# Shortening the start-up path: a shorter expm1 polynomial, coefficient scalings moved to ScalarE, and the first group's left factor moved from GpSimd to VectorE

A Trainium2 kernel in raw Bass, reviewed for correctness before it was run.

## The reference

~~~python
import numpy as np
import jax
import jax.numpy as jnp
def _softmax(x, axis=-1):
    return jax.nn.softmax(x, axis=axis)
def _gelu(x):
    return jax.nn.gelu(x, approximate=True)
def _silu(x):
    return jax.nn.silu(x)
def _sigmoid(x):
    return jax.nn.sigmoid(x)
def _layernorm(x, axis=-1, eps=1e-05):
    m = jnp.mean(x, axis=axis, keepdims=True)
    v = jnp.var(x, axis=axis, keepdims=True)
    return (x - m) / jnp.sqrt(v + eps)
def _scatter_add(tgt, idx, src, axis=0):
    return tgt.at[idx].add(src)
def _segment_sum(src, seg, n):
    return jax.ops.segment_sum(src, seg, n)
kernel_name = 'mk_cond_resid_d2_seqx_r4_3362b5'
def setup_inputs(seed: int=0):
    np.random.seed(seed)
    _w = jnp.asarray
    def _rec_inputs():
        import jax
        import jax.numpy as jnp
        _rk = jax.random.key(seed)
        x = -0.0003929 + 0.9999 * jax.random.normal(jax.random.fold_in(_rk, 1), (32, 64, 1024), jnp.float32)
        _lenS = 64 - jax.random.randint(jax.random.fold_in(_rk, 7), (32,), 0, max(1, 64 // 4) + 1, jnp.int32)
        _lenS2 = 64 - jax.random.randint(jax.random.fold_in(_rk, 8), (32,), 0, max(1, 64 // 4) + 1, jnp.int32)
        itok_B_8_3872 = jax.random.randint(jax.random.fold_in(_rk, 11), (32,), 8, 3873, jnp.int32)
        itok_B_3_7 = jax.random.randint(jax.random.fold_in(_rk, 12), (32,), 3, 8, jnp.int32)
        return (x, itok_B_8_3872, itok_B_3_7)
    x, itok_B_8_3872, itok_B_3_7 = _rec_inputs()
    def _L0_cond_setup():
        import math
        import jax, jax.numpy as jnp
        import numpy as np
        H, N, B, L = (64, 64, 16, 1024)
        DT_MIN, DT_MAX = (0.001, 0.1)
        def _get_kernel(log_dt, C, log_A_real, A_imag, length):
            Cc = C[..., 0] + 1j * C[..., 1]
            dt = jnp.exp(log_dt)
            A = -jnp.exp(log_A_real) + 1j * A_imag
            dtA = A * dt[:, None]
            P = dtA[:, :, None] * jnp.arange(length, dtype=jnp.float32)
            Cs = Cc * (jnp.exp(dtA) - 1.0) / A
            K = 2.0 * jnp.einsum('hn,hnl->hl', Cs, jnp.exp(P)).real
            return K
        key = jax.random.key(seed)
        ks = jax.random.split(key, 6)
        u = jax.random.normal(ks[0], (B, H, L), dtype=jnp.float32)
        length = jax.random.randint(ks[1], (B,), 0, L)
        log_dt = jax.random.uniform(ks[2], (H,), dtype=jnp.float32) * (math.log(DT_MAX) - math.log(DT_MIN)) + math.log(DT_MIN)
        C = jax.random.normal(ks[3], (H, N, 2), dtype=jnp.float32)
        log_A_real = jnp.log(0.5 * jnp.ones((H, N), dtype=jnp.float32))
        A_imag = math.pi * jnp.broadcast_to(jnp.arange(N, dtype=jnp.float32), (H, N))
        D = jax.random.normal(ks[4], (H,), dtype=jnp.float32)
        return {'u': u, 'length': length, 'log_dt': log_dt, 'C': C, 'log_A_real': log_A_real, 'A_imag': A_imag, 'D': D}
    _L0_cond_all = _L0_cond_setup()
    _L0_cond_in = {k: v for k, v in _L0_cond_all.items() if k in ('log_dt', 'C', 'log_A_real', 'A_imag', 'D')}
    del _L0_cond_all
    def _L1_cond_setup():
        import jax, jax.numpy as jnp
        import numpy as np
        MAX_LORAS, OUT, IN = (8, 1024, 1024)
        B, S = (4, 512)
        key = jax.random.key(seed)
        k1, k2, k3 = jax.random.split(key, 3)
        x = jax.random.normal(k1, (B, S, IN), dtype=jnp.float32)
        weight = jax.random.normal(k2, (MAX_LORAS, OUT, IN), dtype=jnp.float32) * 0.02
        adapter_ids = jax.random.randint(k3, (B,), 0, MAX_LORAS, dtype=jnp.int32)
        return {'x': x, 'weight': weight, 'adapter_ids': adapter_ids}
    _L1_cond_all = _L1_cond_setup()
    _L1_cond_in = {k: v for k, v in _L1_cond_all.items() if k in ('weight',)}
    del _L1_cond_all
    return {'x': x, 'itok_B_8_3872': itok_B_8_3872, 'itok_B_3_7': itok_B_3_7, 'L0_cond_log_dt': _L0_cond_in['log_dt'], 'L0_cond_C': _L0_cond_in['C'], 'L0_cond_log_A_real': _L0_cond_in['log_A_real'], 'L0_cond_A_imag': _L0_cond_in['A_imag'], 'L0_cond_D': _L0_cond_in['D'], 'L1_cond_weight': _L1_cond_in['weight']}
def reference(x, itok_B_8_3872, itok_B_3_7, L0_cond_log_dt, L0_cond_C, L0_cond_log_A_real, L0_cond_A_imag, L0_cond_D, L1_cond_weight):
    import jax
    import jax.numpy as jnp
    def _L0_cond_ref(u, length, log_dt, C, log_A_real, A_imag, D):
        import math
        import jax, jax.numpy as jnp
        import numpy as np
        H, N, B, L = (64, 64, 16, 1024)
        DT_MIN, DT_MAX = (0.001, 0.1)
        def _get_kernel(log_dt, C, log_A_real, A_imag, length):
            Cc = C[..., 0] + 1j * C[..., 1]
            dt = jnp.exp(log_dt)
            A = -jnp.exp(log_A_real) + 1j * A_imag
            dtA = A * dt[:, None]
            P = dtA[:, :, None] * jnp.arange(length, dtype=jnp.float32)
            Cs = Cc * (jnp.exp(dtA) - 1.0) / A
            K = 2.0 * jnp.einsum('hn,hnl->hl', Cs, jnp.exp(P)).real
            return K
        Bq, Hq, Lq = u.shape
        mask = (jnp.arange(Lq) < length[:, None]).astype(u.dtype)
        u_m = u * mask[:, None, :]
        kernel = _get_kernel(log_dt, C, log_A_real, A_imag, Lq)
        n = 2 * Lq
        k_f = jnp.fft.rfft(kernel, n=n)
        u_f = jnp.fft.rfft(u_m, n=n)
        y = jnp.fft.irfft(u_f * k_f, n=n)[..., :Lq]
        y = y + u_m * D[:, None]
        return y * mask[:, None, :]
    def _L1_cond_ref(x, weight, adapter_ids):
        import jax, jax.numpy as jnp
        import numpy as np
        MAX_LORAS, OUT, IN = (8, 1024, 1024)
        B, S = (4, 512)
        w = weight[adapter_ids]
        return jnp.einsum('bsi,boi->bso', x, w)
    x = x + _L0_cond_ref(x, itok_B_8_3872, L0_cond_log_dt, L0_cond_C, L0_cond_log_A_real, L0_cond_A_imag, L0_cond_D)
    x = x + _L1_cond_ref(x, L1_cond_weight, itok_B_3_7)
    return x
_drawn_inputs = setup_inputs
def setup_inputs(seed=0):
    import zlib
    import numpy as np
    out = dict(_drawn_inputs(seed))
    spreads = {'L0_cond_log_A_real': (-0.6931471824645996, 0.2)}
    factors = {}
    for name, (base, spread) in spreads.items():
        noise = np.random.default_rng([zlib.crc32(name.encode()), seed]).standard_normal(out[name].shape)
        drawn = base * np.exp(spread * noise) if base else spread * noise
        out[name] = jnp.asarray(drawn.astype(out[name].dtype))
    for name, factor in factors.items():
        out[name] = (out[name] * factor).astype(out[name].dtype)
    return out
~~~

## The kernel before

This version passed the check below.

Parts that the change does not touch are left out, as marked.

~~~python
import math
from contextlib import ExitStack
import concourse.bass as bass
from concourse import mybir
class Chain:
    def __init__(self, engine, semaphore):
        self.engine, self.semaphore, self.base, self.n = engine, semaphore, 0, 0
    def turn(self, base):
        self.base, self.n = base, 0
    def mark(self, instruction):
        self.n += 1
        instruction.then_inc(self.semaphore, 1)
    def link(self, instruction):
        self.mark(instruction)
        self.engine.wait_ge(self.semaphore, self.base + self.n)
def ssm_conv_then_adapter_kernel(nc, x_in, control_in, params_in, w_in, out):
    f32, f32r, f16, i32 = mybir.dt.float32, mybir.dt.float32r, mybir.dt.float16, mybir.dt.int32
    ALU = mybir.AluOpType
    ACT = mybir.ActivationFunctionType
    AX = mybir.AxisListType.X
    P = 128
    B, H, L = out.shape
    N = P // 2
    NA = w_in.shape[0]
    NB = L // P
    COL = NB * B
    GH = 8
    NG = H // GH
    NPAIR = GH // 2
    S = 32
    KROW = L + P
    COPIES = 32
    RUN = P // COPIES
    Q = 4
    CQ = NB // Q
    SLOTS = (B + NA) // 2
    SURE = B // 2
    POS = 2 * (SLOTS + 1)
    FIELDS = 8
    F_B0, F_B1, F_FIRST, F_ADAPTER, F_TWO, F_ACTIVE, F_NUMBER, F_ODD = range(FIELDS)
    WARM_START, WARM_SECOND, WARM_MIDDLE = 26, 16, 9
    PEEL = 4
    HALF = L // 2
    SCALED = 3
    INV_2PI = 1.0 / (2.0 * math.pi)
    TWO_PI_HI = 6.28125
    TWO_PI_LO = 2.0 * math.pi - TWO_PI_HI
    PI_BELOW = 3.141592
    TWO_PI = 2.0 * math.pi
    HALF_BELOW = PI_BELOW / TWO_PI
    LOG2E = 1.0 / math.log(2.0)
    LN2_HI = 0.693359375
    LN2_LO = math.log(2.0) - LN2_HI
    ctx = ExitStack()
    with ctx:
        def sem(name):
            return ctx.enter_context(nc.semaphore(name))
        def tile(where, name, shape, dt=f32):
            return where.enter_context(nc.sbuf_tensor(name, shape, dt))
        z = tile(ctx, "z", [P, H, COL])
        z_group = z[:, :, :].rearrange("p (g h) n -> p g (h n)", g=NG)
        z_pair = z[:, :, :].rearrange("p (k e) n -> p k e n", e=2)
        z_hcb = z[:, :, :].rearrange("p h (c b) -> p c h b", c=NB)
        mask = tile(ctx, "mask", [P, NB, B])
        ident = tile(ctx, "ident", [P, P])
        table = tile(ctx, "table", [1, (SLOTS + 1) * FIELDS], i32)
        late_slices = tile(ctx, "late_slices", [P, 2, NB, 2])
        w_hi = tile(ctx, "w_hi", [P, NB, L], f32r)
        with ExitStack() as early:
            skip_row = tile(early, "skip_row", [P, GH])
            k_scaled = tile(early, "k_scaled", [S, GH, S])
            ones = tile(early, "ones", [P, P])
# ... lines 73 to 77 left out
        with ExitStack() as early:
# ... lines 79 to 81 left out
            sine = tile(early, "sine", [P, 2, GH, S])
            factor = tile(early, "factor", [P, 2, GH, S])
            swapped = tile(early, "swapped", [P, GH, S])
            left = tile(early, "left", [P, GH, S])
            k_tile = tile(early, "k_tile", [S, GH, S, 2], f16)
            ctl = tile(early, "ctl", [P, 1024])
# ... lines 88 to 104 left out
        params = small_tile(6 * H)
        exponent = params[:, 0:2 * H]
        a_im, c_ri = params[:, 2 * H:3 * H], params[:, 3 * H:5 * H]
        c_re, c_im = c_ri[:, 0:H], c_ri[:, H:2 * H]
        d_row = params[:, 5 * H:6 * H]
        kint, scale2 = (scratch[:, 2 * i * H:2 * (i + 1) * H].bitcast(i32) for i in (0, 1))
        rest, expm, expd = (scratch[:, 2 * i * H:2 * (i + 1) * H] for i in (2, 3, 4))
        scale2f = scale2.bitcast(f32)
        dt_, ea = expd[:, 0:H], expd[:, H:2 * H]
        dre = small_tile(H)
        dre_clamped = small_tile(H)
        ang2 = small_tile(2 * H)
        dim = ang2[:, 0:H]
# ... lines 118 to 120 left out
        e_ri = small_tile(2 * H)
        c_over_a = ang2
        signed = c_ri
        turned = small_tile(2 * H)
        product = small_tile(2 * H)
        crossed = small_tile(2 * H)
        inverse = small_tile(H)
        alpha_beta = small_tile(2 * H)
        alpha, beta = alpha_beta[:, 0:H], alpha_beta[:, H:2 * H]
# ... lines 130 to 138 left out
        cols = small_tile(5)
        quarter, halfpi, sign, lowest, highest = (cols[:, i:i + 1] for i in range(5))
        corner = small_tile(S)
        t_iota = small_tile(NB)
# ... lines 143 to 169 left out
        banks = [ctx.enter_context(nc.psum_tensor(f"bank{i}", [P, 512], f32)) for i in range(8)]
# ... lines 171 to 175 left out
        k_row = nc.dram_tensor("k_row", [H, KROW], f32, kind="Internal")
        k_rows = k_row[:, P:KROW].rearrange("(g h) (a b) -> g a h b", g=NG, a=S)
        k_dram = nc.dram_tensor("k_padded", [H, COPIES, KROW], f32, kind="Internal")
# ... lines 179 to 190 left out
        sin2_ready = sem("sin2_ready")
        coef_ready = sem("coef_ready")
        least_ready, slots_placed = sem("least_ready"), sem("slots_placed")
        table_rows, table_ready = sem("table_rows"), sem("table_ready")
        angle_step = sem("angle_step")
        angle_ready, sine_ready = sem("angle_ready"), sem("sine_ready")
        factor_ready, swap_ready = sem("factor_ready"), sem("swap_ready")
        left_ready = sem("left_ready")
        skip_ready = sem("skip_ready")
        bound_ready, k_bound_summed = sem("bound_ready"), sem("k_bound_summed")
        x_sums_ready, x_bound_summed = sem("x_sums_ready"), sem("x_bound_summed")
        scale_step = sem("scale_step")
        x_scale_ready, x_hi_ready, x_lo_ready = sem("x_scale_ready"), sem("x_hi_ready"), sem("x_lo_ready")
        coef_scaled = sem("coef_scaled")
        k_made, k_scaled_ready = sem("k_made"), sem("k_scaled_ready")
        k_hi_ready, k_out = sem("k_hi_ready"), sem("k_out")
        k_stored, k_copied = sem("k_stored"), sem("k_copied")
        pair_copied = [sem(f"pair_copied{k}") for k in range(NPAIR)]
        zeros_ready, zeros_stored = sem("zeros_ready"), sem("zeros_stored")
        strip_in = [[sem(f"strip_in{k}_{e}") for e in range(2)] for k in range(NPAIR)]
        conv_done = sem("conv_done")
        masked = sem("masked")
        added, added_last = sem("added"), sem("added_last")
        late_hi_ready, late_lo_ready = sem("late_hi_ready"), sem("late_lo_ready")
        early_hi_ready, early_lo_ready = sem("early_hi_ready"), sem("early_lo_ready")
        raw_in = [sem(f"raw_in{q}") for q in range(Q)]
# ... lines 217 to 223 left out
        NCONST = 17
# ... lines 225 to 247 left out
        def _(sp):
# ... lines 249 to 257 left out
            def copy_rows(g):
                sp.wait_ge(k_stored, 16 * (g + 1))
                sp.dma_start(k_dram[g * GH:(g + 1) * GH].rearrange("h q n -> q h n"),
                             k_row[g * GH:(g + 1) * GH].unsqueeze(0).to_broadcast([COPIES, GH, KROW])
                             ).then_inc(k_copied, 16)
            def copy_rows_of_pair(g, k):
                sp.wait_ge(k_stored, 16 * (g + 1))
                h = g * GH + 2 * k
                sp.dma_start(k_dram[h:h + 2].rearrange("h q n -> q h n"),
                             k_row[h:h + 2].unsqueeze(0).to_broadcast([COPIES, 2, KROW])
                             ).then_inc(pair_copied[k], 16)
            def load_strips(g, k):
# ... lines 270 to 299 left out
            first_adapter = sp.value_load(least_adapter[0:1, 0:1], min_val=0, max_val=NA - 1)
            sp.wait_ge(factor_ready, NG)
            load_weights(0, first_adapter, 0)
            load_weights(0, first_adapter, 1)
# ... lines 304 to 339 left out
        def _(pool):
            chain = Chain(pool, pool_step)
            constant = Chain(pool, consts)
            constant.link(nc.gpsimd.memset(quarter[0:N, :], 0.25))
            constant.link(nc.gpsimd.memset(quarter[N:P, :], 0.0))
            constant.link(nc.gpsimd.memset(halfpi[0:N, :], math.pi / 2))
            constant.link(nc.gpsimd.memset(halfpi[N:P, :], 0.0))
            constant.link(nc.gpsimd.memset(sign[0:N, :], 2.0))
            constant.link(nc.gpsimd.memset(lowest[0:N, :], -HALF_BELOW - 0.25))
            constant.link(nc.gpsimd.memset(lowest[N:P, :], -HALF_BELOW))
            constant.link(nc.gpsimd.memset(highest[0:N, :], HALF_BELOW - 0.25))
            constant.link(nc.gpsimd.memset(highest[N:P, :], HALF_BELOW))
            constant.link(nc.gpsimd.memset(sign[N:P, :], -2.0))
            exact = dict(allow_small_or_imprecise_dtypes=True)
            constant.link(nc.gpsimd.iota(power[:, 0:S], [[S, S]], base=0, channel_multiplier=0, **exact))
# ... lines 355 to 359 left out
            constant.link(nc.gpsimd.memset(ones[:, :], 1.0))
            chain.link(nc.gpsimd.memset(corner, 0.0))
            chain.link(nc.gpsimd.memset(corner[0:1, 0:1], 1.0))
            chain.link(nc.gpsimd.memset(below, 1.0))
            chain.link(nc.gpsimd.affine_select(out=below, in_=below, compare_op=ALU.is_gt, fill=0.0,
                                               base=0, pattern=[[-1, B]], channel_multiplier=1))
            chain.link(nc.gpsimd.memset(ident[:, :], 1.0))
            chain.link(nc.gpsimd.affine_select(out=ident[:, :], in_=ident[:, :], compare_op=ALU.is_equal, fill=0.0,
                                               base=0, pattern=[[-1, P]], channel_multiplier=1))
            constant.link(nc.gpsimd.memset(values[:, 0:1], 1.0))
            pool.wait_ge(params_loaded, 16)
            chain.link(nc.gpsimd.memset(skip_row[:, :], 0.0))
            pool.wait_ge(coef_ready, 2)
            base = chain.n
            PER = 2
            def left_factor(g):
                chain.turn(base + PER * g)
                pool.wait_ge(factor_ready, g + 1)
                if not (isinstance(g, int) and g == 0):
                    pool.wait_ge(k_made, g)
                if isinstance(g, int) and g == 1:
                    pool.wait_ge(coef_scaled, 2)
                nc.gpsimd.tensor_copy(skip_row[0:1, :], d_row[0:1, bass.ds(g * GH, GH)]).then_inc(skip_ready, 1)
                chain.link(nc.gpsimd.tensor_tensor(left[:, :, :], factor[:, 0, :, :],
                                                   alpha[:, bass.ds(g * GH, GH)].unsqueeze(2).to_broadcast([P, GH, S]),
                                                   ALU.mult))
                pool.wait_ge(swap_ready, 2 * (g + 1))
                chain.link(nc.gpsimd.tensor_tensor(swapped[:, :, :], swapped[:, :, :],
                                                   beta[:, bass.ds(g * GH, GH)].unsqueeze(2).to_broadcast([P, GH, S]),
                                                   ALU.mult))
                nc.gpsimd.tensor_tensor(left[:, :, :], left[:, :, :], swapped[:, :, :], ALU.add).then_inc(left_ready, 1)
            def add_masked(g, pairs=range(NPAIR)):
                pool.wait_ge(x_loaded, g + 1)
                for k in pairs:
                    n = g * NPAIR + k
                    pool.wait_ge(masked, 2 * (n + 1))
                    nc.gpsimd.tensor_tensor(z_pair[:, bass.ds(n, 1)].rearrange("p o e n -> p (o e n)"),
                                            z_pair[:, bass.ds(n, 1)].rearrange("p o e n -> p (o e n)"),
                                            mid[:, k % 2, :, :].rearrange("p e n -> p (e n)"), ALU.add).then_inc(added, 1)
            left_factor(0)
            left_factor(1)
            left_factor(2)
            add_masked(0, [0, 1, 2])
            left_factor(3)
            with pool.Fori(1, NG - 3) as g:
                add_masked(g - 1, [3])
                add_masked(g, [0])
                left_factor(g + 3)
                add_masked(g, [1, 2])
            add_masked(NG - 4, [3])
            add_masked(NG - 3)
            def add_identity(s, quarters=range(Q)):
                for q in quarters:
                    pool.wait_ge(raw_in[q], 16 * (s + 1))
                    for c in range(CQ * q, CQ * (q + 1)):
                        diagonal = raw(q)[:, c - CQ * q, c * P:(c + 1) * P]
# ... lines 416 to 419 left out
            add_identity(0, [0])
            pool.wait_ge(late_lo_ready, 1)
            add_masked(NG - 1, [2])
            add_identity(0, [1, 2, 3])
            def slot(s):
                first = field(pool, s, F_FIRST, 1)
                with pool.If(first == 1):
                    add_identity(s)
                with pool.Else():
                    pool.wait_ge(diag_ready, NB * s)
                    pool.sem_inc(diag_ready, NB)
            pool.wait_ge(table_ready, 1)
            with pool.Fori(1, SLOTS) as s:
                slot(s)
        @block.scalar
        def _(act):
            def scaled_magnitudes(g):
                for h in range(g * GH, (g + 1) * GH):
                    last = nc.scalar.activation(mag[:, :, h, :], power.rearrange("p (e s) -> p e s", e=2), ACT.Exp,
                                                scale=dre[:, h:h + 1])
                last.then_inc(mag_ready, 1)
            def rest_of_magnitudes():
# ... lines 442 to 449 left out
            def sines(g):
                act.wait_ge(angle_ready, g + 1)
                if not (isinstance(g, int) and g == 0):
                    act.wait_ge(factor_ready, g)
                nc.scalar.activation(sine[:, :, :, :].rearrange("p e h s -> p (e h s)"),
                                     phase[:, :, :, :].rearrange("p e h s -> p (e h s)"),
                                     ACT.Sin, bias=halfpi, scale=TWO_PI).then_inc(sine_ready, 1)
            def exchange(g):
                act.wait_ge(factor_ready, g + 1)
                if not (isinstance(g, int) and g == 0):
                    act.wait_ge(left_ready, g)
                nc.scalar.copy(swapped[0:N, :, :], factor[N:P, 0, :, :]).then_inc(swap_ready, 1)
                nc.scalar.copy(swapped[N:P, :, :], factor[0:N, 0, :, :]).then_inc(swap_ready, 1)
            def k_high(g):
                if isinstance(g, int) and g == 0:
# ... lines 465 to 483 left out
            def x_high(g):
                act.wait_ge(x_scale_ready, g + 1)
                if not (isinstance(g, int) and g < 2):
                    act.wait_ge(conv_done, (g - 1) * NPAIR)
                nc.scalar.activation(x16[:, bass.ds(g % 2, 1), 0, :].rearrange("p o n -> p (o n)"),
                                     z_group[:, bass.ds(g, 1), :].rearrange("p o n -> p (o n)"), ACT.Copy,
                                     scale=x_scale[:, bass.ds(g, 1)]).then_inc(x_hi_ready, 1)
            sines(0)
            act.wait_ge(zeros_ready, 1)
            act.dma_start(k_row[:, 0:P], mid[0:H, 0, 0, 0:P]
                          ).then_inc(zeros_stored, 16)
            scaled_magnitudes(1)
            sum_x(0)
            exchange(0)
            scaled_magnitudes(2)
            act.wait_ge(coef_ready, 2)
            nc.scalar.activation(sin2[:, 0:1], angle2[:, 0:1], ACT.Sin)
            k_high(0)
            store_k(0)
            sines(1)
            exchange(1)
            x_high(0)
            k_high(1)
            store_k(1)
            sines(2)
# ... lines 509 to 579 left out
            split_high(0)
            act.wait_ge(added, NG * NPAIR - 1)
            act.wait_ge(added_last, 1)
            slot_loop(act, slot)
            last_slot(act, finish_last)
        @block.vector
        def _(dve):
            v = nc.vector
            chain = Chain(dve, dve_step)
            link = chain.link
            steps = Chain(dve, angle_step)
            scale_chain = Chain(dve, scale_step)
            def expm1_parts(x, n):
                k, r, e = kint[:, 0:n], rest[:, 0:n], expm[:, 0:n]
                link(v.tensor_scalar(x, x, -87.0, 88.0, ALU.max, ALU.min))
                link(v.tensor_scalar(k, x, LOG2E, None, ALU.mult))
                link(v.scalar_tensor_tensor(r, k, -LN2_HI, x, ALU.mult, ALU.add))
                link(v.scalar_tensor_tensor(r, k, -LN2_LO, r, ALU.mult, ALU.add))
                link(v.tensor_scalar(e, r, 1.0 / math.factorial(7), None, ALU.mult))
                for d in range(6, 0, -1):
                    link(v.scalar_tensor_tensor(e, e, 1.0 / math.factorial(d), r, ALU.add, ALU.mult))
                link(v.tensor_scalar(scale2[:, 0:n], k, 127.0, float(1 << 23), ALU.add, ALU.mult))
            def reduce_angle(r, k, x, limits, last):
                link(v.tensor_scalar(k, x, INV_2PI, None, ALU.mult))
                link(v.scalar_tensor_tensor(x, k, -TWO_PI_HI, x, ALU.mult, ALU.add))
                link(v.scalar_tensor_tensor(r, k, -TWO_PI_LO, x, ALU.mult, ALU.add))
                last(v.tensor_scalar(r, r, *limits, ALU.max, ALU.min))
            v.memset(mid[0:H, 0, 0, 0:P], 0.0).then_inc(zeros_ready, 1)
            dve.wait_ge(params_loaded, 16)
            expm1_parts(exponent, 2 * H)
            link(v.scalar_tensor_tensor(expd, expm, 1.0, scale2f, ALU.add, ALU.mult))
            v.scalar_tensor_tensor(dre, ea, -1.0, dt_, ALU.mult, ALU.mult).then_inc(dre_ready, 1)
            link(v.tensor_tensor(dim, a_im, dt_, ALU.mult))
            link(v.tensor_scalar(ang2[:, H:2 * H], dim, 0.5, None, ALU.mult))
            reduce_angle(angle2, kint, ang2, (-PI_BELOW, PI_BELOW), lambda i: i.then_inc(angles2, 1))
            dve.wait_ge(angles2, 1)
            link(v.tensor_scalar(turn_dim, angle2[:, 0:H], INV_2PI, None, ALU.mult))
            dve.wait_ge(consts, NCONST + 1)
            def angles(g):
                steps.turn(3 * g)
                if not (isinstance(g, int) and g == 0):
                    dve.wait_ge(sine_ready, g)
                steps.link(v.tensor_tensor(phase[:, :, :, :],
                                     turn_dim[:, bass.ds(g * GH, GH)].unsqueeze(1).unsqueeze(3).to_broadcast([P, 2, GH, S]),
                                     power.rearrange("p (e s) -> p e s", e=2).unsqueeze(2).to_broadcast([P, 2, GH, S]),
                                     ALU.mult))
                t, k = (a[:, :, :, :].rearrange("p e h s -> p (e h s)") for a in (phase, turns))
                steps.link(v.tensor_scalar(k, t, quarter, None, ALU.add))
                steps.link(v.tensor_tensor(t, t, k, ALU.subtract))
                v.tensor_scalar(t, t, lowest, highest, ALU.max, ALU.min).then_inc(angle_ready, 1)
            def factors(g):
                dve.wait_ge(sine_ready, g + 1)
                dve.wait_ge(mag_ready, min(g, SCALED) + 1 if isinstance(g, int) else SCALED + 1)
                if not (isinstance(g, int) and g == 0):
                    dve.wait_ge(k_made, g)
                v.tensor_tensor(factor[:, :, :, :], sine[:, :, :, :], mag[:, :, bass.ds(g * GH, GH), :],
                                ALU.mult).then_inc(factor_ready, 1)
            def first_k_scaled():
                dve.wait_ge(k_made, 1)
                v.tensor_tensor(k_scaled[:, :, :], k_ps[0:S, 0:GH * S].rearrange("a (h b) -> a h b", h=GH),
                                k_scale[0:S, 0:GH].unsqueeze(2).to_broadcast([S, GH, S]),
                                ALU.mult).then_inc(k_scaled_ready, 1)
            def scale_coefficients():
                rest_of_heads = halves(alpha_beta)[:, :, GH:H]
                v.tensor_tensor(rest_of_heads, rest_of_heads,
                                k_scale[:, GH:H].unsqueeze(1).to_broadcast([P, 2, H - GH]), ALU.mult).then_inc(coef_scaled, 1)
                v.tensor_tensor(d_row[0:1, GH:H], d_row[0:1, GH:H], k_scale[0:1, GH:H], ALU.mult).then_inc(coef_scaled, 1)
            def k_low(g):
                dve.wait_ge(k_hi_ready, g + 1)
# ... lines 649 to 652 left out
                v.tensor_tensor(k_tile[:, :, :, 1], rows, k_tile[:, :, :, 0], ALU.subtract
                                ).then_inc(k_out, 1)
            def powers_of_two(bound, exponent_, negated, scale, inverse, link):
                link(v.tensor_scalar(exponent_, bound.bitcast(i32), 2.0 ** -23, -0.25, ALU.mult, ALU.add))
                link(v.tensor_scalar(negated, exponent_, 18.0, -2.0 ** 23, ALU.max, ALU.mult))
                v.tensor_scalar(scale, negated, 1.0, 268.0 * 2.0 ** 23, ALU.mult, ALU.add)
                link(v.tensor_scalar(inverse, negated, -1.0, -14.0 * 2.0 ** 23, ALU.mult, ALU.add))
            def x_scales(g):
                scale_chain.turn(4 * g)
                dve.wait_ge(x_bound_summed, g + 1)
                one = bass.ds(g, 1)
                scale_chain.link(v.tensor_reduce(x_bound, x_bound_ps, AX, ALU.max))
                powers_of_two(x_bound, x_exponent[:, 0:1], x_exponent[:, 1:2], x_scale_i[:, one], x_inverse_i[:, one],
                              scale_chain.link)
                v.tensor_scalar(xk_inverse[:, bass.ds(g * GH, GH)], k_inverse[:, bass.ds(g * GH, GH)],
                                x_inverse[:, one], None, ALU.mult).then_inc(x_scale_ready, 1)
            def x_low(g):
                dve.wait_ge(x_hi_ready, g + 1)
# ... lines 671 to 679 left out
                dve.wait_ge(x_scale_ready, g + 1)
                for e in range(2):
                    v.scalar_tensor_tensor(mid[:, k % 2, e, :], conv_ps[k][:, e * COL:(e + 1) * COL],
                                           xk_inverse[:, bass.ds(2 * n + e, 1)],
                                           mask[:, :, :].rearrange("p c b -> p (c b)"),
                                           ALU.mult, ALU.mult).then_inc(masked, 1)
            angles(0)
            def halves(t):
                return t.rearrange("p (e h) -> p e h", e=2)
            def both(t):
                return t.unsqueeze(1).to_broadcast([P, 2, H])
            c_ri2, product2, crossed2 = (halves(t) for t in (c_ri, product, crossed))
            chain.mark(v.tensor_scalar(dre_clamped, dre, 1.0, None, ALU.mult))
            chain.mark(v.tensor_tensor(product[:, 0:H], ea, ea, ALU.mult))
            link(v.tensor_tensor(product[:, H:2 * H], a_im, a_im, ALU.mult))
            link(v.tensor_tensor(inverse, product[:, 0:H], product[:, H:2 * H], ALU.add))
            link(v.reciprocal(inverse, inverse))
            chain.mark(v.tensor_tensor(product2, c_ri2, both(ea), ALU.mult))
            link(v.tensor_tensor(crossed2, c_ri2, both(a_im), ALU.mult))
            chain.mark(v.tensor_tensor(c_over_a[:, 0:H], crossed[:, H:2 * H], product[:, 0:H], ALU.subtract))
            link(v.scalar_tensor_tensor(c_over_a[:, H:2 * H], crossed[:, 0:H], -1.0, product[:, H:2 * H],
                                        ALU.mult, ALU.subtract))
            link(v.tensor_tensor(halves(c_over_a), halves(c_over_a), both(inverse), ALU.mult))
            chain.mark(v.tensor_scalar(signed, c_over_a, sign, None, ALU.mult))
            chain.mark(v.tensor_scalar(turned[:, 0:H], c_over_a[:, H:2 * H], -2.0, None, ALU.mult))
            chain.mark(v.tensor_scalar(turned[:, H:2 * H], c_over_a[:, 0:H], -2.0, None, ALU.mult))
            expm1_parts(dre_clamped, H)
            e, sc = expm[:, 0:H], scale2f[:, 0:H]
            link(v.tensor_tensor(e, e, sc, ALU.mult))
            link(v.scalar_tensor_tensor(e, sc, -1.0, e, ALU.add, ALU.add))
            dve.wait_ge(sin2_ready, 1)
            half_sin, full_sin = sin2[:, H:2 * H], sin2[:, 0:H]
            chain.mark(v.scalar_tensor_tensor(e_ri[:, H:2 * H], e, 1.0, full_sin, ALU.add, ALU.mult))
            link(v.scalar_tensor_tensor(product[:, 0:H], half_sin, -2.0, half_sin, ALU.mult, ALU.mult))
            link(v.scalar_tensor_tensor(product[:, 0:H], e, 1.0, product[:, 0:H], ALU.add, ALU.mult))
            link(v.tensor_tensor(e_ri[:, 0:H], e, product[:, 0:H], ALU.add))
            chain.mark(v.tensor_tensor(product, e_ri, signed, ALU.mult))
            link(v.tensor_tensor(crossed, e_ri, turned, ALU.mult))
            v.tensor_tensor(alpha, product[:, 0:H], product[:, H:2 * H], ALU.subtract).then_inc(coef_ready, 1)
            v.tensor_tensor(beta, crossed[:, 0:H], crossed[:, H:2 * H], ALU.add).then_inc(coef_ready, 1)
            factors(0)
            dve.wait_ge(coef_ready, 2)
            bound = c_over_a[:, 0:H]
            chain.mark(v.scalar_tensor_tensor(product, alpha_beta, -1.0, alpha_beta, ALU.mult, ALU.max))
            link(v.scalar_tensor_tensor(crossed[:, 0:H], d_row, -1.0, d_row, ALU.mult, ALU.max))
            link(v.tensor_tensor(product[:, 0:H], product[:, 0:H], product[:, H:2 * H], ALU.add))
            v.scalar_tensor_tensor(bound, crossed[:, 0:H], 1.0 / P, product[:, 0:H], ALU.mult, ALU.add
                                   ).then_inc(bound_ready, 1)
            dve.wait_ge(k_bound_summed, 1)
            powers_of_two(k_bound_ps, kint[:, 0:H], kint[:, H:2 * H], k_scale_i, k_inverse_i, link)
            first_k_scaled()
            scale_coefficients()
            k_low(0)
            angles(1)
            x_scales(0)
            factors(1)
            dve.wait_ge(control_loaded, 16)
            link(v.tensor_copy(lens, lens_i))
            link(v.tensor_tensor(mask[:, :, :], lens.unsqueeze(1).to_broadcast([P, NB, B]),
                                 t_iota.unsqueeze(2).to_broadcast([P, NB, B]), ALU.is_gt))
            angles(2)
            k_low(1)
            x_low(0)
            factors(2)
            late = slice(SCALED * GH, H)
            v.tensor_tensor(mag[:, :, late, :],
                            dre[:, late].unsqueeze(1).unsqueeze(3).to_broadcast([P, 2, H - SCALED * GH, S]),
                            power.rearrange("p (e s) -> p e s", e=2).unsqueeze(2).to_broadcast([P, 2, H - SCALED * GH, S]),
                            ALU.mult).then_inc(e_ready, 1)
            angles(3)
# ... lines 750 to 752 left out
            def turn(g):
# ... lines 754 to 757 left out
                if not (isinstance(g, int) and g == NG - 3):
                    factors(g + 3)
                x_low(g + 1)
                mask_pair(g, 1)
# ... lines 762 to 768 left out
            mask_pair(0, 2)
            factors(3)
            mask_pair(0, 3)
            angles(4)
# ... lines 773 to 775 left out
            mask_pair(1, 1)
            factors(4)
            x_low(2)
            mask_pair(1, 2)
# ... lines 780 to 787 left out
            link(v.tensor_tensor(ids, ids_i, wrap, ALU.add))
            link(v.tensor_scalar(ids, ids, 0.0, NA - 1.0, ALU.max, ALU.min))
            v.tensor_reduce(least_adapter, ids[0:1, 0:B], AX, ALU.min).then_inc(least_ready, 1)
            link(v.tensor_scalar(same, ids[:, 0:B], own, None, ALU.is_equal))
            link(v.tensor_tensor(same, same, below, ALU.mult))
            link(v.reduce_sum(rank, same, AX))
            is_a3 = is_a.rearrange("p (a b) -> p a b", a=NA)
            link(v.tensor_tensor(is_a3, ids[:, 0:B].unsqueeze(1).to_broadcast([B, NA, B]),
                                 iota_a.unsqueeze(2).to_broadcast([B, NA, B]), ALU.is_equal))
            link(v.reduce_sum(count, is_a3, AX))
# ... lines 798 to 871 left out
            def split_late(k):
# ... lines 873 to 879 left out
                for j in range(2):
                    chain.mark(v.tensor_tensor(late_slices[:, j, :, :].unsqueeze(3),
                                               z_hcb[:, :, heads, bass.ds(first_slot[j], 1)],
                                               mid[:, k % 2, :, :].rearrange("p e (c b) -> p c e b", c=NB)[:, :, :, bass.ds(first_slot[j], 1)],
                                               ALU.add))
                dve.wait_ge(dve_step, chain.n)
                v.tensor_copy(late(z_hi), late_slices[:, :, :, :]).then_inc(late_hi_ready, 1)
                dve.wait_ge(late_hi_ready, k - 1)
# ... lines 888 to 903 left out
        def _(pe):
            mm = nc.tensor.matmul
            def k_rows_made(g):
                pe.wait_ge(left_ready, g + 1)
                pe.wait_ge(skip_ready, g + 1)
                if isinstance(g, int) and g == 1:
                    pe.wait_ge(k_scaled_ready, 1)
                elif not (isinstance(g, int) and g == 0):
                    pe.wait_ge(k_out, g)
                for i in range(GH):
                    mm(k_ps[0:S, i * S:(i + 1) * S], left[:, i, :], factor[:, 1, i, :], start=(i == 0), stop=False)
                last = mm(k_ps[0:S, 0:GH * S].rearrange("a (h b) -> a h b", b=S)[:, :, 0], corner, skip_row[:, :],
                          start=False, stop=True)
                last.then_inc(k_made, 1)
            def convolve(g, k, between=None):
                if k == 0:
                    pe.wait_ge(x_lo_ready, g + 1)
                if not (isinstance(g, int) and g == 0):
                    pe.wait_ge(masked, 2 * ((g - 1) * NPAIR + k + 1))
                for e in range(2):
                    if e == 1 and between is not None:
                        between()
                    pe.wait_ge(strip_in[k][e], 16 * (g + 1))
                    col = (2 * k + e) * COL
                    for d in range(NB):
                        for k_part, x_part in ((0, 0), (0, 1), (1, 0)):
                            last = mm(conv_ps[k][:, e * COL + d * B:(e + 1) * COL], strips16[:, k, e, k_part, d, :],
                                      x16[:, bass.ds(g % 2, 1), x_part, col:col + (NB - d) * B].rearrange("p o n -> p (o n)"),
                                      start=(d == 0 and k_part == x_part), stop=(d == NB - 1 and k_part == 1))
                last.then_inc(conv_done, 1)
            def sum_x_bound(g):
                pe.wait_ge(x_sums_ready, NPAIR * (g + 1))
                if not (isinstance(g, int) and g == 0):
                    pe.wait_ge(x_scale_ready, g)
                mm(x_bound_ps, ones[:, :], x_sums, start=True, stop=True).then_inc(x_bound_summed, 1)
            pe.wait_ge(consts, NCONST + 1)
            sum_x_bound(0)
            pe.wait_ge(bound_ready, 1)
            mm(k_bound_ps, ones[:, :], c_over_a[:, 0:H], start=True, stop=True).then_inc(k_bound_summed, 1)
            k_rows_made(0)
            for _ in range(WARM_START):
                mm(banks[5][:, 0:P], ones[:, :], ones[:, :], start=True, stop=True)
            k_rows_made(1)
            for _ in range(WARM_SECOND):
                mm(banks[5][:, 0:P], ones[:, :], ones[:, :], start=True, stop=True)
            convolve(0, 0)
            sum_x_bound(1)
            convolve(0, 1, lambda: k_rows_made(2))
            convolve(0, 2)
            convolve(0, 3)
            convolve(1, 0)
            convolve(1, 1, lambda: k_rows_made(3))
            sum_x_bound(2)
            convolve(1, 2)
            convolve(1, 3)
            k_rows_made(4)
            sum_x_bound(3)
            with pe.Fori(2, NG - 3) as g:
# ... lines 962 to 964 left out
                sum_x_bound(g + 2)
                convolve(g, 3, lambda: k_rows_made(g + 3))
            for k in range(NPAIR):
                if k == NPAIR - 1:
# ... lines 969 to 1026 left out
def kernel(**inputs):
# ... lines 1028 to 1032 left out
    B, H, L = x.shape
    P, GH, Q = 128, 8, 4
    NB = L // P
# ... lines 1036 to 1039 left out
    NA = w.shape[0]
    arrays = {
        "x": x.reshape(B, H // GH, GH, NB, P).transpose(1, 4, 2, 3, 0).reshape(H // GH, P, GH * NB * B),
        "control": np.concatenate([np.tile(lens, (P, 1)), np.tile(ids, (P, 1)), np.tile(ids, P // B)[:, None]], 1),
        "params": np.concatenate([np.tile(log_dt, (P, 1)), *(np.tile(m.T, (2, 1)) for m in (log_a, a_imag, c[..., 0], c[..., 1])),
                                  np.tile(d, (P, 1))], 1),
# ... lines 1046 to 1049 left out
    args = [nc.dram_tensor(f"in_{k}", v.shape, mb.dt.from_np(v.dtype), kind="ExternalInput").ap() for k, v in arrays.items()]
    out = nc.dram_tensor("out", (B, H, L), mb.dt.float32, kind="ExternalOutput").ap()
# ... lines 1052 to 1054 left out
~~~

## The change

The change shortens the serial work before the first convolution kernel rows can be made. A six-term fitted polynomial replaces the seven-term Taylor series for expm1, and the clamp reads `dre` directly, which saves a copy. ScalarE takes over the three scalings that make `signed` and `turned`, while VectorE goes on with expm1 and computes `factors(0)` early. VectorE also builds group 0's `left` right after `alpha` and `beta`, GpSimd only copies that group's skip row, and TensorE makes the first kernel rows before the bound matmul.

~~~diff
--- before.py
+++ after.py
@@ -50,8 +50,10 @@
     HALF_BELOW = PI_BELOW / TWO_PI
     LOG2E = 1.0 / math.log(2.0)
     LN2_HI = 0.693359375
     LN2_LO = math.log(2.0) - LN2_HI
+    EXPM1 = (1.0000000107605733, 0.4999999810134337, 0.16666504885199937,
+             0.04166714011696623, 0.00836921706179314, 0.0013888872874332563)
     ctx = ExitStack()
     with ctx:
         def sem(name):
             return ctx.enter_context(nc.semaphore(name))
@@ -200,8 +202,9 @@
         bound_ready, k_bound_summed = sem("bound_ready"), sem("k_bound_summed")
         x_sums_ready, x_bound_summed = sem("x_sums_ready"), sem("x_bound_summed")
         scale_step = sem("scale_step")
         x_scale_ready, x_hi_ready, x_lo_ready = sem("x_scale_ready"), sem("x_hi_ready"), sem("x_lo_ready")
+        quotient_ready, signed_ready = sem("quotient_ready"), sem("signed_ready")
         coef_scaled = sem("coef_scaled")
         k_made, k_scaled_ready = sem("k_made"), sem("k_scaled_ready")
         k_hi_ready, k_out = sem("k_hi_ready"), sem("k_out")
         k_stored, k_copied = sem("k_stored"), sem("k_copied")
@@ -368,9 +371,8 @@
                                                base=0, pattern=[[-1, P]], channel_multiplier=1))
             constant.link(nc.gpsimd.memset(values[:, 0:1], 1.0))
             pool.wait_ge(params_loaded, 16)
             chain.link(nc.gpsimd.memset(skip_row[:, :], 0.0))
-            pool.wait_ge(coef_ready, 2)
             base = chain.n
             PER = 2
             def left_factor(g):
                 chain.turn(base + PER * g)
@@ -395,9 +397,9 @@
                     pool.wait_ge(masked, 2 * (n + 1))
                     nc.gpsimd.tensor_tensor(z_pair[:, bass.ds(n, 1)].rearrange("p o e n -> p (o e n)"),
                                             z_pair[:, bass.ds(n, 1)].rearrange("p o e n -> p (o e n)"),
                                             mid[:, k % 2, :, :].rearrange("p e n -> p (e n)"), ALU.add).then_inc(added, 1)
-            left_factor(0)
+            nc.gpsimd.tensor_copy(skip_row[0:1, :], d_row[0:1, 0:GH]).then_inc(skip_ready, 1)
             left_factor(1)
             left_factor(2)
             add_masked(0, [0, 1, 2])
             left_factor(3)
@@ -492,8 +494,12 @@
             act.wait_ge(zeros_ready, 1)
             act.dma_start(k_row[:, 0:P], mid[0:H, 0, 0, 0:P]
                           ).then_inc(zeros_stored, 16)
             scaled_magnitudes(1)
+            act.wait_ge(quotient_ready, 1)
+            nc.scalar.activation(signed, c_over_a, ACT.Copy, scale=sign).then_inc(signed_ready, 1)
+            nc.scalar.activation(turned[:, 0:H], c_over_a[:, H:2 * H], ACT.Copy, scale=-2.0).then_inc(signed_ready, 1)
+            nc.scalar.activation(turned[:, H:2 * H], c_over_a[:, 0:H], ACT.Copy, scale=-2.0).then_inc(signed_ready, 1)
             sum_x(0)
             exchange(0)
             scaled_magnitudes(2)
             act.wait_ge(coef_ready, 2)
@@ -588,26 +594,26 @@
             chain = Chain(dve, dve_step)
             link = chain.link
             steps = Chain(dve, angle_step)
             scale_chain = Chain(dve, scale_step)
-            def expm1_parts(x, n):
+            def expm1_parts(source, x, n):
                 k, r, e = kint[:, 0:n], rest[:, 0:n], expm[:, 0:n]
-                link(v.tensor_scalar(x, x, -87.0, 88.0, ALU.max, ALU.min))
+                link(v.tensor_scalar(x, source, -87.0, 88.0, ALU.max, ALU.min))
                 link(v.tensor_scalar(k, x, LOG2E, None, ALU.mult))
                 link(v.scalar_tensor_tensor(r, k, -LN2_HI, x, ALU.mult, ALU.add))
                 link(v.scalar_tensor_tensor(r, k, -LN2_LO, r, ALU.mult, ALU.add))
-                link(v.tensor_scalar(e, r, 1.0 / math.factorial(7), None, ALU.mult))
-                for d in range(6, 0, -1):
-                    link(v.scalar_tensor_tensor(e, e, 1.0 / math.factorial(d), r, ALU.add, ALU.mult))
+                link(v.tensor_scalar(e, r, EXPM1[-1], None, ALU.mult))
+                for c in EXPM1[-2::-1]:
+                    link(v.scalar_tensor_tensor(e, e, c, r, ALU.add, ALU.mult))
                 link(v.tensor_scalar(scale2[:, 0:n], k, 127.0, float(1 << 23), ALU.add, ALU.mult))
             def reduce_angle(r, k, x, limits, last):
                 link(v.tensor_scalar(k, x, INV_2PI, None, ALU.mult))
                 link(v.scalar_tensor_tensor(x, k, -TWO_PI_HI, x, ALU.mult, ALU.add))
                 link(v.scalar_tensor_tensor(r, k, -TWO_PI_LO, x, ALU.mult, ALU.add))
                 last(v.tensor_scalar(r, r, *limits, ALU.max, ALU.min))
             v.memset(mid[0:H, 0, 0, 0:P], 0.0).then_inc(zeros_ready, 1)
             dve.wait_ge(params_loaded, 16)
-            expm1_parts(exponent, 2 * H)
+            expm1_parts(exponent, exponent, 2 * H)
             link(v.scalar_tensor_tensor(expd, expm, 1.0, scale2f, ALU.add, ALU.mult))
             v.scalar_tensor_tensor(dre, ea, -1.0, dt_, ALU.mult, ALU.mult).then_inc(dre_ready, 1)
             link(v.tensor_tensor(dim, a_im, dt_, ALU.mult))
             link(v.tensor_scalar(ang2[:, H:2 * H], dim, 0.5, None, ALU.mult))
@@ -688,9 +694,8 @@
                 return t.rearrange("p (e h) -> p e h", e=2)
             def both(t):
                 return t.unsqueeze(1).to_broadcast([P, 2, H])
             c_ri2, product2, crossed2 = (halves(t) for t in (c_ri, product, crossed))
-            chain.mark(v.tensor_scalar(dre_clamped, dre, 1.0, None, ALU.mult))
             chain.mark(v.tensor_tensor(product[:, 0:H], ea, ea, ALU.mult))
             link(v.tensor_tensor(product[:, H:2 * H], a_im, a_im, ALU.mult))
             link(v.tensor_tensor(inverse, product[:, 0:H], product[:, H:2 * H], ALU.add))
             link(v.reciprocal(inverse, inverse))
@@ -698,13 +703,11 @@
             link(v.tensor_tensor(crossed2, c_ri2, both(a_im), ALU.mult))
             chain.mark(v.tensor_tensor(c_over_a[:, 0:H], crossed[:, H:2 * H], product[:, 0:H], ALU.subtract))
             link(v.scalar_tensor_tensor(c_over_a[:, H:2 * H], crossed[:, 0:H], -1.0, product[:, H:2 * H],
                                         ALU.mult, ALU.subtract))
-            link(v.tensor_tensor(halves(c_over_a), halves(c_over_a), both(inverse), ALU.mult))
-            chain.mark(v.tensor_scalar(signed, c_over_a, sign, None, ALU.mult))
-            chain.mark(v.tensor_scalar(turned[:, 0:H], c_over_a[:, H:2 * H], -2.0, None, ALU.mult))
-            chain.mark(v.tensor_scalar(turned[:, H:2 * H], c_over_a[:, 0:H], -2.0, None, ALU.mult))
-            expm1_parts(dre_clamped, H)
+            v.tensor_tensor(halves(c_over_a), halves(c_over_a), both(inverse), ALU.mult).then_inc(quotient_ready, 1)
+            expm1_parts(dre, dre_clamped, H)
+            factors(0)
             e, sc = expm[:, 0:H], scale2f[:, 0:H]
             link(v.tensor_tensor(e, e, sc, ALU.mult))
             link(v.scalar_tensor_tensor(e, sc, -1.0, e, ALU.add, ALU.add))
             dve.wait_ge(sin2_ready, 1)
@@ -712,14 +715,21 @@
             chain.mark(v.scalar_tensor_tensor(e_ri[:, H:2 * H], e, 1.0, full_sin, ALU.add, ALU.mult))
             link(v.scalar_tensor_tensor(product[:, 0:H], half_sin, -2.0, half_sin, ALU.mult, ALU.mult))
             link(v.scalar_tensor_tensor(product[:, 0:H], e, 1.0, product[:, 0:H], ALU.add, ALU.mult))
             link(v.tensor_tensor(e_ri[:, 0:H], e, product[:, 0:H], ALU.add))
+            dve.wait_ge(signed_ready, 3)
             chain.mark(v.tensor_tensor(product, e_ri, signed, ALU.mult))
             link(v.tensor_tensor(crossed, e_ri, turned, ALU.mult))
             v.tensor_tensor(alpha, product[:, 0:H], product[:, H:2 * H], ALU.subtract).then_inc(coef_ready, 1)
             v.tensor_tensor(beta, crossed[:, 0:H], crossed[:, H:2 * H], ALU.add).then_inc(coef_ready, 1)
-            factors(0)
             dve.wait_ge(coef_ready, 2)
+            dve.wait_ge(factor_ready, 1)
+            chain.mark(v.tensor_tensor(left[:, :, :], factor[:, 0, :, :],
+                                       alpha[:, 0:GH].unsqueeze(2).to_broadcast([P, GH, S]), ALU.mult))
+            dve.wait_ge(swap_ready, 2)
+            link(v.tensor_tensor(swapped[:, :, :], swapped[:, :, :],
+                                 beta[:, 0:GH].unsqueeze(2).to_broadcast([P, GH, S]), ALU.mult))
+            v.tensor_tensor(left[:, :, :], left[:, :, :], swapped[:, :, :], ALU.add).then_inc(left_ready, 1)
             bound = c_over_a[:, 0:H]
             chain.mark(v.scalar_tensor_tensor(product, alpha_beta, -1.0, alpha_beta, ALU.mult, ALU.max))
             link(v.scalar_tensor_tensor(crossed[:, 0:H], d_row, -1.0, d_row, ALU.mult, ALU.max))
             link(v.tensor_tensor(product[:, 0:H], product[:, 0:H], product[:, H:2 * H], ALU.add))
@@ -937,11 +947,11 @@
                     pe.wait_ge(x_scale_ready, g)
                 mm(x_bound_ps, ones[:, :], x_sums, start=True, stop=True).then_inc(x_bound_summed, 1)
             pe.wait_ge(consts, NCONST + 1)
             sum_x_bound(0)
+            k_rows_made(0)
             pe.wait_ge(bound_ready, 1)
             mm(k_bound_ps, ones[:, :], c_over_a[:, 0:H], start=True, stop=True).then_inc(k_bound_summed, 1)
-            k_rows_made(0)
             for _ in range(WARM_START):
                 mm(banks[5][:, 0:P], ones[:, :], ones[:, :], start=True, stop=True)
             k_rows_made(1)
             for _ in range(WARM_SECOND):
~~~

## The check

The check is the build for the chip, then a run in the instruction-level simulator with its race detector on. The run must end, and the outputs must be finite and agree with the reference within bounds. The ways it can end:

A. it passes
B. a data race: two accesses to the same memory (SBUF, PSUM or DRAM) that nothing orders, a PSUM bank conflict among them
C. a semaphore race: a wait that different increments can meet, or an increment or clear that is not ordered with a wait and can change what the wait sees
D. deadlock or hang: instructions wait on each other for ever, whether the build finds the cycle, the simulator stops, or the run times out
E. NaN or inf turns up in an output or on the way
F. wrong values: finite, but they differ from the reference by more than the check allows
G. a read of memory that was never written or still holds another tile's data, or an access out of bounds
H. the build refuses the kernel: no space, an operand or instruction that the hardware rules do not allow, or a check of the builder such as low-precision accumulation
I. the chip stops the program with an error

## The review, before the run

**Pool step counter (least trusted).** `left_factor(g)` begins with `chain.turn(base + PER * g)`, where `base = chain.n` and `PER = 2`. The wait targets are therefore absolute. Group g assumes that `pool_step` already holds `base + 2*g`, two counts from each earlier group.

Before the change, `left_factor(0)` supplied the first two counts through its two `chain.link` calls. Now that call is replaced by `nc.gpsimd.tensor_copy(skip_row[0:1, :], d_row[0:1, 0:GH]).then_inc(skip_ready, 1)`, which raises only `skip_ready`. VectorE's replacement multiplies count on its own chain, `Chain(dve, dve_step)`. Neither `base`, `PER` nor the `turn` line changed.

With numbers: `pool_step` equals `base` when `left_factor(1)` starts. `turn(base + 2)` sets `n` to 0. The first link multiplies into `left` and raises `pool_step` to `base + 1`. Then `wait_ge(pool_step, base + 2 + 1)` asks for `base + 3`. Pool is the engine that raises this semaphore, and it is stopped at the wait. No changed line supplies the missing two counts, so Pool never leaves.

The waits ahead of that point can all be met: `factor_ready` 2 and `coef_scaled` 2 come from VectorE, and `k_made` 1 comes from TensorE. Pool therefore does reach the stuck wait. `left_ready` then stays at 1. TensorE stops in `k_rows_made(1)` at `left_ready` 2, so `k_made` stays at 1 and no second group of kernel rows exists. ScalarE and VectorE then starve in the `k_high(1)`/`k_low(1)` steps.

**left and swapped, group 0.** VectorE waits `coef_ready` 2, `factor_ready` 1 and `swap_ready` 2. The `link` after `swapped` covers the marked `left` write too. TensorE reads after `left_ready` 1. Pool's next write of `left` waits `k_made` 1, and ScalarE's next write of `swapped` waits `left_ready` 1. Safe.

**left_ready has two producers.** VectorE raises it first, and Pool can raise it only after `k_made` 1, which needs that first increment. Ordered.

**skip_row.** The copy follows the linked memset and `params_loaded`. The next copy waits `k_made` 1. `scale_coefficients` writes `d_row[0:1, GH:H]`, disjoint from columns 0 to GH. Safe.

**signed, turned, c_over_a.** `signed` aliases `c_ri`, whose last VectorE reads precede the quotient. ScalarE waits `quotient_ready` 1. It raises `signed_ready` three times, and VectorE waits for 3 before reading the results. VectorE overwrites `c_over_a` with `bound` only after that. `sign` is ordered through `angle_ready`, since VectorE waited for the constants. Safe.

**Early factors(0).** It needs `sine_ready` 1 and `mag_ready` 1. ScalarE's new wait on `quotient_ready` is met earlier in VectorE's order, so these two engines form no cycle.

**TensorE order.** `k_rows_made(0)` needs `left_ready` 1 and `skip_ready` 1, and neither depends on `k_bound_summed`. The bank layout is not shown. In the old order VectorE's read of `k_bound_ps` was already unordered with `k_rows_made(0)`, so the two evidently do not share a bank.

**Numerics.** `EXPM1[-2::-1]` visits indices 4 to 0, giving r·(c0 + … + c5·r^5). The leading coefficient is off by about 1e-8, below fp32 resolution. `expm1_parts(dre, dre_clamped, H)` leaves `dre` intact for the magnitudes. VectorE's chain targets follow its own Python count. Safe.

**Operands.** A ScalarE Copy with a [P,1] scale is already used in `x_high`. The new VectorE multiplies have the old Pool shapes.

Chances: A 3%, B 2%, C 2%, D 90%, E 0.5%, F 1%, G 0.5%, H 0.5%, I 0.5%.

Forecast: D

## The result

The version deadlocked.

~~~text
DeadlockException: Deadlock detected!
simulate(): machine quiescent with 7 timeline(s) still parked — deadlock:
  core 0 I-100: parked on SemWait { wait: SyncWait { sync_type: semaphore, id: 140, ant_name: Some("k_stored"), wait_mode: sem_ge_imm, wait_value: Some(32), wait_reg: None }, receive_overhead_ns: 0 }
  core 0 I-1491: parked on SemWait { wait: SyncWait { sync_type: semaphore, id: 107, ant_name: Some("pool_step"), wait_mode: sem_ge_imm, wait_value: Some(10), wait_reg: None }, receive_overhead_ns: 8 }
  core 0 I-1780: parked on SemWait { wait: SyncWait { sync_type: semaphore, id: 136, ant_name: Some("k_made"), wait_mode: sem_ge_imm, wait_value: Some(2), wait_reg: None }, receive_overhead_ns: 4 }
  core 0 I-2863: parked on SemWait { wait: SyncWait { sync_type: semaphore, id: 138, ant_name: Some("k_hi_ready"), wait_mode: sem_ge_imm, wait_value: Some(2), wait_reg: None }, receive_overhead_ns: 7 }
  core 0 I-2865: parked on DeviceAcquire { device: Engine { engine: DVE, component: WAIT_STAGE }, role: OTHER, parts: DeviceParts { mask: 65535, mode: 0 } }
  core 0 I-2868: parked on DeviceAcquire { device: Engine { engine: DVE, component: WAIT_STAGE }, role: OTHER, parts: DeviceParts { mask: 65535, mode: 0 } }
  core 0 I-4135: parked on SemWait { wait: SyncWait { sync_type: semaphore, id: 123, ant_name: Some("left_ready"), wait_mode: sem_ge_imm, wait_value: Some(2), wait_reg: None }, receive_overhead_ns: 12 }
  Core 0: PL waits for an instruction of its own.
  The program has branches, so an instruction said to be still to come may never run.
  Core 0: PL is stuck at I-1491 (EventSemaphore, just before kernel.py:389): pool_step (Sem107) is 8 and must be >= 10. PL I-1492 (TensorTensor, kernel.py:389) would add 1, but comes 1 instruction after this wait, on the same engine; 6 more instructions would add to it.
  Core 0: DVE is stuck at I-2863 (TensorTensor, kernel.py:659): k_hi_ready (Sem138) is 1 and must be >= 2. ACT I-1781 (TensorCopy, kernel.py:473) would add 1, but comes 1 instruction after I-1780, where ACT is stuck; 4 more instructions would add to it.
  Core 0: ACT is stuck at I-1780 (EventSemaphore, just before kernel.py:473): k_made (Sem136) is 1 and must be >= 2. PE I-4144 (Matmult, kernel.py:925) would add 1, but comes 9 instructions after I-4135, where PE is stuck; 4 more instructions would add to it.
[cut]
~~~

## The repair

A later version passed the same check. Against the failing version:

~~~diff
--- before.py
+++ after.py
@@ -366,20 +366,20 @@
             chain.link(nc.gpsimd.memset(below, 1.0))
             chain.link(nc.gpsimd.affine_select(out=below, in_=below, compare_op=ALU.is_gt, fill=0.0,
                                                base=0, pattern=[[-1, B]], channel_multiplier=1))
             chain.link(nc.gpsimd.memset(ident[:, :], 1.0))
             chain.link(nc.gpsimd.affine_select(out=ident[:, :], in_=ident[:, :], compare_op=ALU.is_equal, fill=0.0,
                                                base=0, pattern=[[-1, P]], channel_multiplier=1))
             constant.link(nc.gpsimd.memset(values[:, 0:1], 1.0))
             pool.wait_ge(params_loaded, 16)
             chain.link(nc.gpsimd.memset(skip_row[:, :], 0.0))
-            base = chain.n
             PER = 2
+            base = chain.n - PER
             def left_factor(g):
                 chain.turn(base + PER * g)
                 pool.wait_ge(factor_ready, g + 1)
                 if not (isinstance(g, int) and g == 0):
                     pool.wait_ge(k_made, g)
                 if isinstance(g, int) and g == 1:
                     pool.wait_ge(coef_scaled, 2)
                 nc.gpsimd.tensor_copy(skip_row[0:1, :], d_row[0:1, bass.ds(g * GH, GH)]).then_inc(skip_ready, 1)
                 chain.link(nc.gpsimd.tensor_tensor(left[:, :, :], factor[:, 0, :, :],
~~~

## Why

The fault is a self-wait on GpSimd. `Chain` counts completions of one engine's own instructions on one semaphore. After `turn(base)`, `link` waits for the absolute value `self.base + self.n`. `left_factor(g)` starts with `chain.turn(base + PER * g)`, with `PER = 2` and `base = chain.n`. Group g's targets therefore assume that every earlier group, group 0 included, has already added two to `pool_step`.

In the old code `left_factor(0)` added those two through its two `chain.link` calls. The change replaces that call with `nc.gpsimd.tensor_copy(skip_row[0:1, :], d_row[0:1, 0:GH]).then_inc(skip_ready, 1)`, which raises only `skip_ready`. The moved multiplies are counted by VectorE's chain on `dve_step`. `base` was left as it was.

The printed code before `base` has seven `chain.link` calls: two for `corner`, two for `below`, two for `ident` and one for `skip_row`. So `base` is 7, which agrees with the tool's figures. In `left_factor(1)`, `turn` sets the chain's base to 9. The first link's multiply into `left` raises `pool_step` from 7 to 8, and its wait asks for 10. The tool says `pool_step` "is 8 and must be >= 10".

In code order the wait comes first. The next instruction that would add to the semaphore, the multiply into `swapped`, comes after it on the same engine. The tool places it "1 instruction after this wait" and counts six more. That is two each for `left_factor(2)`, `left_factor(3)` and the call in the loop body.

The other engines follow:
- Pool's `left_ready` increment for group 1 stands behind the stuck wait, so TensorE parks in `k_rows_made(1)` on `left_ready` 2.
- TensorE's `k_made` increment for group 1 stands behind that wait, so ScalarE parks on `k_made` 2.
- ScalarE's next `k_hi_ready` increment stands behind its own wait, so VectorE parks on `k_hi_ready` 2, the value `k_low(1)` asks for.
- The wait for `k_stored` 32 matches the copies of group 1 on the sync engine.

These four do not close a cycle of their own. All hang from Pool.

The repair sets `base = chain.n - PER`, which is 5. Group 1 then turns to 7 and waits for 8 and 9. Group 2 turns to 9 and waits for 10 and 11. With H = 64, NG is 8, so the loop's `g + 3` runs over groups 4 to 7. The last target is 5 + 14 + 2 = 21, exactly 7 plus two for each of seven groups.

This cures the fault: each wait again matches the completion of the instruction before it. Moving `PER = 2` up a line only lets the new expression use it. Since only these lines changed and the later version passed, the shorter polynomial, the scalings on ScalarE, the early `factors(0)` and the new TensorE order play no part in the deadlock.

The evidence does not settle how much time the change saves.

## On a chip

Yes, by reading the code, though this was not run on a chip: GpSimd would wait for an increment that only its own later instruction gives, and the execute would time out. The Trainium skill's "Debugging Trainium Hangs" page lists an unsatisfiable set of semaphore waits among the usual causes of kernel hangs.

## The review in hindsight

The review was right, and for the right cause. The deciding step was to read the targets of `chain.turn(base + PER * g)` as absolute values and ask who still supplies group 0's two counts. It saw that the new copy raises `skip_ready` alone and that VectorE's multiplies count on `dve_step`. The stuck wait at `base + 3`, with the semaphore at `base + 1`, is what the tool reports as 10 and 8. The downstream stops it named, `k_rows_made(1)` and then `k_high(1)`/`k_low(1)`, match the parked waits.

It also checked that the waits ahead of the stuck one could be met, so Pool really gets there. It left `base` symbolic although the seven printed links before it give 7. That cost nothing here.

## What to carry to other kernels

When work moves from one engine to another, or the first trip of a series is peeled off, list every semaphore increment that the removed code made, including counters an engine keeps on itself. Then recompute each absolute target of the form base plus count times trip for the first trip that remains. If a target exceeds what earlier instructions can supply, and every further increment stands behind the wait on the same engine, that engine never goes on. Compare the last target with the total number of increments as well.
